# A change to a kernel

A Trainium2 kernel in raw Bass. Each change is traced through the code before it is run; then its result is given, and at the end why.

## The inputs

From the reference program:

~~~python
kernel_name = 'mk_macaron_d1_jaxref_r4_82be6f'
~~~

The reference program's inputs, by name, type and shape:

~~~text
L0_attn_x: float32 [16, 1024, 256]
L0_attn_W_qkv: float32 [256, 768]
L0_attn_b_qkv: float32 [768]
L0_attn_W_out: float32 [256, 256]
L0_attn_b_out: float32 [256]
L0_ffn_slot_init: float32 [64, 256]
L0_ffn_w1: float32 [512, 128]
L0_ffn_b1: float32 [128]
L0_ffn_w2: float32 [128, 64]
L0_ffn_b2: float32 [64]
L0_ffn_tau: float32 [1]
L0_ffn_Wih: float32 [768, 256]
L0_ffn_Whh: float32 [768, 256]
L0_ffn_bih: float32 [768]
L0_ffn_bhh: float32 [768]
L0_ffn_wq: float32 [256, 64]
L0_ffn_bq: float32 [64]
L0_ffn_wk: float32 [256, 64]
L0_ffn_bk: float32 [64]
L0_ffn_wv: float32 [256, 256]
L0_ffn_bv: float32 [256]
L0_ffn_ln_g: float32 [256]
L0_ffn_ln_b: float32 [256]
L0_ffn_wvp: float32 [256, 256]
L0_ffn_bvp: float32 [256]
L0_ffn_wo: float32 [256, 256]
L0_ffn_bo: float32 [256]
~~~

## The kernel

This version passes the check below. Parts that the changes do not touch are left out, as marked.

~~~python
from contextlib import ExitStack
import concourse.bass as bass
from concourse import mybir
F32 = mybir.dt.float32
BF16 = mybir.dt.bfloat16
ALU = mybir.AluOpType
ACT = mybir.ActivationFunctionType
AX = mybir.AxisListType
P = 128
HALF = 512
EPS = 1e-5
NEG = -3.0e38
# ... lines 13 to 25 left out
def build_setup(nc, ctx, d):
    D, F = d["L0_ffn_w1"].shape[0] // 2, d["L0_ffn_w1"].shape[1]
    S = d["L0_ffn_slot_init"].shape[0]
    G3 = d["L0_ffn_Wih"].shape[0]
    KT, MT = D // P, G3 // P
    c = Consts()
    c.D, c.F, c.S, c.G3, c.KT, c.MT = D, F, S, G3, KT, MT
    def sb(name, shape, dt=F32):
        return ctx.enter_context(nc.sbuf_tensor(name, shape, dt))
    c.ident = sb("ident", [P, P])
    c.ones = sb("ones", [P, P])
    c.neg_half = sb("neg_half", [P, 8])
# ... lines 38 to 41 left out
    c.wih_t = sb("wih_t", [P, KT, G3])
    c.gate_bias = sb("gate_bias", [P, MT])
    c.gh_t = sb("gh_t", [P, MT, S])
    c.slots_t = sb("slots_t", [P, KT, S])
    c.wq = sb("wq", [P, KT, S])
    c.wk = sb("wk", [P, KT, S])
    c.bq = sb("bq", [S, 1])
    c.bk = sb("bk", [S, 1])
    c.wv = sb("wv", [P, KT, D])
    c.bv = sb("bv", [P, D])
    c.ln_g = sb("ln_g", [P, KT])
    c.ln_b = sb("ln_b", [P, KT])
    c.wvp = sb("wvp", [P, KT, D])
    c.bvp = sb("bvp", [P, KT])
    c.wo = sb("wo", [P, KT, D])
    with ExitStack() as own:
        def tmp(name, shape, dt=F32):
            return own.enter_context(nc.sbuf_tensor(name, shape, dt))
        def sem(name):
            return ctx.enter_context(nc.semaphore(name))
# ... lines 62 to 78 left out
        ps = own.enter_context(nc.psum_tensor("ps_setup", [P, 8, HALF], F32))
# ... lines 80 to 161 left out
        def _(dve):
# ... lines 163 to 190 left out
            for m in range(MT):
                bias = both_bias if m < 2 * KT else hh_bias
# ... lines 193 to 197 left out
def build_ffn(nc, c, tag, x_in, x_out, bo):
    B, T, D = x_in.shape
    S, KT, MT, F = c.S, c.KT, c.MT, c.F
    TT = T // P
    NS = B * S
    PAIRS = B // 2
    R = 4
    def rows(t, b):
        return t[bass.ds(b, 1)].rearrange("a (p t) d -> (a p) t d", t=TT)
    with ExitStack() as ctx:
        def sb(name, shape, dt=F32, on=ctx):
            return on.enter_context(nc.sbuf_tensor(f"{tag}_{name}", shape, dt))
        def sem(name):
            sems.append(ctx.enter_context(nc.semaphore(f"{tag}_{name}")))
            return sems[-1]
        sems = []
        alpha_t = sb("alpha_t", [P, PAIRS, T])
        si_t = sb("si_t", [P, KT, NS])
        slot_out = sb("slot_out", [P, PAIRS, 2, D])
        with ExitStack() as own:
            x_ring = sb("x_ring", [P, R, TT, D + 1], F32, own)
            stats = sb("stats", [P, TT, 6], F32, own)
            mean_var = sb("mean_var", [P, TT, 2], F32, own)
            waited = sb("waited", [P, 1], F32, own)
            var_eps = sb("var_eps", [P, TT], F32, own)
            rstd = sb("rstd", [P, TT], F32, own)
# ... lines 224 to 281 left out
            def _(sp):
                for r in range(R):
                    sp.dma_start(x_ring[:, r, :, 0:D], rows(x_in, r)).then_inc(x_loaded[r], 16)
                def load(b, q, r, n):
                    if 2 <= n < B - 2:
                        sp.wait_ge(si_ready, b - 1)
                        sp.dma_start(x_ring[:, (r + 2) % R, :, 0:D], rows(x_in, b + 2)).then_inc(x_loaded[(r + 2) % R], 16)
                over_batches(sp, load)
            @block.gpsimd
            def _(pool):
                pool.memset(x_ring[:, :, :, D:D + 1], 1.0).then_inc(ones_set, 1)
                def rsqrt(b):
                    pool.wait_ge(var_ready, b + 1)
                    pool.tensor_tensor(rstd[:, :], var_eps[:, :], c.neg_half[:, 0:TT], ALU.pow).then_inc(rstd_ready, 1)
# ... lines 296 to 302 left out
            def _(dve):
                def statistics(b, r):
                    base = b * (2 * TT)
                    dve.wait_ge(x_loaded[r], b * (16 // R) + (16 - r * (16 // R)))
                    for t in range(TT):
                        dve.bn_stats(stats[:, t, :], x_ring[:, r, t, 0:D]).then_inc(stat_step, 1)
                    dve.wait_ge(stat_step, base + TT)
                    dve.memset(waited[:, :], 0.0)
                    for t in range(TT):
                        dve.bn_aggr(mean_var[:, t, :], stats[:, t, :]).then_inc(stat_step, 1)
                    dve.wait_ge(stat_step, base + 2 * TT)
                    dve.tensor_scalar(var_eps[:, :], mean_var[:, :, 1], EPS, None, ALU.add).then_inc(var_ready, 1)
                def normalise(b, r):
                    dve.wait_ge(rstd_ready, b + 1)
                    dve.scalar_tensor_tensor(shift[:, :], mean_var[:, :, 0], -1.0, rstd[:, :], ALU.mult,
                                             ALU.mult).then_inc(shift_set, 1)
# ... lines 319 to 322 left out
                def find_top(b):
                    dve.wait_ge(logit_ready, b + 1)
                    dve.tensor_tensor(logit[:, :, :], ps_logit[:, :, :], c.b2[:, :].unsqueeze(1).to_broadcast([P, TT, S]),
                                      ALU.add).then_inc(logit_taken, 1)
# ... lines 327 to 331 left out
                    dve.tensor_tensor(shifted[:, :, :], logit[:, :, :], top8[:, :, 0:1].to_broadcast([P, TT, S]),
                                      ALU.subtract).then_inc(shift_ready, 1)
# ... lines 334 to 336 left out
                def weigh(b, pair, r, n):
                    dve.wait_ge(top_step, b * (2 * TT) + 2 * TT)
                    dve.wait_ge(exp_done, b + 1)
                    dve.scalar_tensor_tensor(picked[:, :, :], rest[:, :, :], NEG, expd[:, :, :], ALU.is_equal,
                                             ALU.mult).then_inc(pick_step, 1)
                    dve.wait_ge(pick_step, b * 3 + 1)
                    dve.tensor_reduce(total[:, :], picked[:, :, :], AX.X, ALU.add).then_inc(pick_step, 1)
# ... lines 344 to 346 left out
                    if n >= R:
                        dve.wait_ge(at_ready, pair - 1)
                    dve.tensor_tensor(alpha[:, r // 2, :, r % 2, :], picked[:, :, :],
                                      inv_total[:, :].unsqueeze(2).to_broadcast([P, TT, S]),
                                      ALU.mult).then_inc(alpha_ready, 1)
                def divide(pairs, n):
                    dve.wait_ge(si_ready, pairs * 2)
                    dve.tensor_scalar(den_eps[:, :], ps_si[:, D:D + 1], 1e-8, None, ALU.add).then_inc(den_step, 1)
# ... lines 355 to 359 left out
                    dve.tensor_scalar(si_rows[:, :], ps_si[:, 0:D], den_inv[:, 0:1], None, ALU.mult).then_inc(si_taken, 1)
# ... lines 361 to 375 left out
            def _(pe):
                def turn_rows(b, r, n, fills):
                    for f in fills:
# ... lines 379 to 382 left out
                        for j in range(4):
                            k, t = divmod(4 * f + j, TT)
                            last = pe.transpose(ps_turn[:, f % 2, j * P:(j + 1) * P],
                                                x_ring[:, r, t, k * P:(k + 1) * P], c.ident[:, :])
                        last.then_inc(turned, 1)
                def hidden(b, n):
# ... lines 389 to 391 left out
                    for h in range(T // HALF):
                        for k in range(KT):
                            last = pe.matmul(ps_hid[:, h, :], c.w1[:, k, :], xn_t[:, k, h * HALF:(h + 1) * HALF],
# ... lines 395 to 403 left out
                def sum_tokens(b, pair, r, n, tiles):
                    e = r % 2
                    if tiles[0] == 0:
                        pe.wait_ge(alpha_ready, b + 1)
                        if n >= 2 and e == 0:
                            pe.wait_ge(si_taken, pair)
                    for t in tiles:
                        last = pe.matmul(ps_si[e * S:(e + 1) * S, 0:D + 1], alpha[:, r // 2, t, e, :], x_ring[:, r, t, :],
                                         start=(t == 0), stop=(t == TT - 1), skip_group_check=True)
                    if t == TT - 1:
                        last.then_inc(si_ready, 1)
                def turn_weights(pairs, r, n):
                    if n >= 5:
                        pe.wait_ge(si_t_ready, pairs - 1)
                    for t in range(TT):
                        last = pe.transpose(ps_at[:, t // 4, (t % 4) * P:(t % 4 + 1) * P],
                                            alpha[:, (r - 3) % R // 2, t].rearrange("p e s -> p (e s)"), c.ident[:, :])
                    last.then_inc(at_ready, 1)
                def turn_sums(pairs):
                    pe.wait_ge(at_taken, pairs - 1)
                    pe.wait_ge(si_taken, pairs - 1)
                    for k in range(KT):
                        last = pe.transpose(ps_at[:, 0, k * P:(k + 1) * P], si_rows[:, k * P:(k + 1) * P], c.ident[:, :])
# ... lines 427 to 449 left out
            def _(act):
                def normalise(b, r):
                    act.wait_ge(shift_set, b + 1)
                    for t in range(LOW, TT):
                        last = act.activation(x_ring[:, r, t, 0:D], x_ring[:, r, t, 0:D], ACT.Identity,
                                              bias=shift[:, t:t + 1], scale=rstd[:, t:t + 1])
                    last.then_inc(xn_high, 1)
                normalise(0, 0)
                def step(b, q, r, n):
                    flat = xn_t[:, :, :].rearrange("p k t -> p (k t)")
                    if n < B:
                        for f in range(FILLS):
                            act.wait_ge(turned, b * FILLS + (f + 1))
                            act.activation(flat[:, f * HALF:(f + 1) * HALF], ps_turn[:, f % 2, :],
                                           ACT.Identity).then_inc(turn_taken, 1)
                    if 1 <= n <= B:
                        act.wait_ge(shift_ready, b)
                        act.activation(expd[:, :, :], shifted[:, :, :], ACT.Exp).then_inc(exp_done, 1)
                    if n < B:
                        act.wait_ge(hid_ready, b + 1)
                        if n >= 1:
                            act.wait_ge(logit_ready, b)
                        act.activation(hid[:, :].rearrange("p (n h) -> p n h", n=2), ps_hid[:, :, :], ACT.Gelu,
                                       bias=c.hid_bias[:, 0:1]).then_inc(gelu_done, 1)
                    if n + 1 < B:
                        normalise(b + 1, (r + 1) % R)
                    pairs = pairs_of(q, r)
                    if n % 2 and 3 <= n <= B + 1:
                        act.wait_ge(at_ready, pairs)
                        act.activation(alpha_t[:, bass.ds(pairs - 1, 1), :].rearrange("p a (n h) -> p (a n) h", n=2),
                                       ps_at[:, :, :], ACT.Identity).then_inc(at_taken, 1)
                    if n % 2 == 0 and n >= 4:
                        act.wait_ge(si_turned, pairs - 1)
                        act.activation(si_t[:, :, bass.ds((pairs - 2) * P, P)],
# ... lines 484 to 489 stand in the diff
            cand = sb("cand", [P, KT, NS], F32, own)
            mix = sb("mix", [P, KT, NS], F32, own)
            mix_z = sb("mix_z", [P, KT, NS], F32, own)
# ... lines 493 to 499 stand in the diff
            s_sum = sb("s_sum", [P, PAIRS], F32, own)
            s_inv = sb("s_inv", [P, PAIRS], F32, own)
            attn = sb("attn", [P, PAIRS, P], F32, own)
            attn_t = sb("attn_t", [P, PAIRS, P], F32, own)
            stats = sb("y_stats", [P, PAIRS, 6], F32, own)
# ... lines 505 to 515 stand in the diff
            v_ready, v_taken = sem("v_ready"), sem("v_taken")
            score_ready, soft_step, soft_exp = sem("score_ready"), sem("soft_step"), sem("soft_exp")
            attn_zero, attn_ready = sem("attn_zero"), sem("attn_ready")
            attn_turned, attn_taken = sem("attn_turned"), sem("attn_taken")
            y_ready, y_step = sem("y_ready"), sem("y_step")
            y_var, y_rstd, yhat_ready = sem("y_var"), sem("y_rstd"), sem("yhat_ready")
            y_turned, yt_ready = sem("y_turned"), sem("yt_ready")
            val_ready, val_taken = sem("val_ready"), sem("val_taken")
            out_ready, out_taken = sem("out_ready"), sem("out_taken")
# ... lines 525 to 530 stand in the diff
                return ap.rearrange("p (n h) -> p n h", h=HALF)
            @block.tensor
            def _(pe):
                def project(n, weights, moving, rows_out=P):
                    for h in range(NH):
                        for k in range(KT):
# ... lines 537 to 587 stand in the diff
                                         start=(k == 0), stop=(k == KT - 1))
                    if pair % 2:
                        last.then_inc(out_ready, 1)
            @block.vector
            def _(dve):
                def per_batch(ap):
                    return ap.unsqueeze(1).to_broadcast([P, B, S])
                def by_batch(ap):
                    return ap.rearrange("p (b s) -> p b s", s=S)
# ... lines 597 to 641 stand in the diff
                    rows_h = slice(h * S, (h + 1) * S)
# ... lines 643 to 665 stand in the diff
                    dve.wait_ge(out_ready, g + 1)
                    for h in range(2):
                        rows_h = slice(h * S, (h + 1) * S)
                        dve.tensor_tensor(slot_out[rows_h, 2 * g:2 * g + 2, h, :],
                                          ps[rows_h, 4 + g, :].rearrange("p (a d) -> p a d", d=D),
                                          b_out[rows_h, :].unsqueeze(1).to_broadcast([S, 2, D]),
                                          ALU.add).then_inc(out_taken, 1)
                dve.wait_ge(out_taken, PAIRS)
# ... lines 674 to 711 stand in the diff
            def over_pairs(eng, step):
                step(0, True)
                with eng.Fori(1, PAIRS // RP, 1) as q:
                    step(q, False)
            @block.sync
# ... lines 717 to 726 stand in the diff
                def step(q, first):
                    for r in range(RP):
                        for t in range(TT):
                            if not (first and r == 0):
                                pe.wait_ge(added, q * (RP * TT) + ((r - 1) * TT + t + 1))
                            pe.matmul(ps[:, t].rearrange("p e d -> p (e d)"),
                                      alpha_t[:, bass.ds(q * RP + r, 1), t * P:(t + 1) * P].rearrange("p a n -> p (a n)"),
                                      slot_out[:, bass.ds(q * RP + r, 1), :, :].rearrange("p a e d -> p (a e d)"),
                                      start=True, stop=True).then_inc(mixed, 1)
                over_pairs(pe, step)
            @block.vector
            def _(dve):
                def step(q, first):
                    for r in range(RP):
# ... lines 741 to 747 stand in the diff
            def _(act):
                def step(q, first):
# ... lines 750 to 756 stand in the diff
        clear(nc, sems)
def build_attention(nc, c, x_in, x_out, w_qkv, b_qkv, w_out, b_out):
    B, T, D = x_in.shape
    KT, TT = D // P, T // P
    H, DH = 16, D // 16
    GH = 4
    NG = H // GH
    CHUNKS = T // HALF
    GU = GH * TT * CHUNKS
    BU = NG * GU
    AHEAD = GU + 16
    NQ = 4
    Q_PARTS, K_PARTS = (0, 0, 1, 0, 2, 1), (0, 1, 0, 2, 0, 1)
    SR = len(Q_PARTS) * DH
    PREP = 3
    B0 = 2
    QK_AT = [76, GU + 54, 2 * GU + 33, 3 * GU + 33]
    X_AT = 93
    V_AT = [70, 86, 2 * GU + 8, 2 * GU + 14]
    RATE = {"turn_x": 4, "qk": 2 * NG, "v": NG, "turn_max": NG, "turn_o": TT, "turn_ctx": TT, "project": TT}
    def jobs(b):
        out = []
        for qt in range(TT):
            out += [(6 + 8 * qt, "turn_o", TT * (b - 1) + qt), (11 + 8 * qt, "turn_ctx", TT * (b - 1) + qt),
                    (16 + 8 * qt, "project", TT * (b - 1) + qt)]
# ... lines 782 to 785 left out
        out += [(at, "v", NG * b + 2 + i) for i, at in enumerate(V_AT)]
# ... lines 787 to 796 left out
    bank_of = {(kind, n % RATE[kind]): 6 + i % 2 for i, (_, kind, n) in enumerate(jobs(B0))}
# ... lines 798 to 801 left out
    for s in range(TT + 2):
        closing += [(s, kind, TT * (B - 1) + s - lag) for lag, kind in enumerate(("turn_o", "turn_ctx", "project"))
                    if 0 <= s - lag < TT]
    before = {}
    holder = {}
    for _, kind, n in opening + [j for b in range(B) for j in body_jobs(b)] + closing:
        bank = bank_of[kind, n % RATE[kind]]
        before[kind, n] = holder.get(bank)
        holder[bank] = (kind, n)
    with ExitStack() as ctx:
        def sb(name, shape, dt=F32):
            return ctx.enter_context(nc.sbuf_tensor(f"attn_{name}", shape, dt))
        def sem(name):
            sems.append(ctx.enter_context(nc.semaphore(f"attn_{name}")))
            return sems[-1]
# ... lines 817 to 826 left out
        stats = sb("stats", [P, TT, 6])
        mean_var = sb("mean_var", [P, TT, 2])
        waited, pool_waited = sb("waited", [P, 1]), sb("pool_waited", [P, 1])
        var_eps = sb("var_eps", [P, TT])
        rstd = sb("rstd", [P, TT])
# ... lines 832 to 838 left out
        probs = sb("probs", [P, NQ, GH, HALF])
# ... lines 840 to 849 left out
        ps = ctx.enter_context(nc.psum_tensor("attn_ps", [P, 8, HALF], F32))
# ... lines 851 to 865 left out
        stored = sem("stored")
# ... lines 867 to 884 left out
        def rows(t, b, b0, ahead=0):
            at = b if isinstance(b, int) else b[1]
            return t[bass.ds(at + ahead, 1)].rearrange("a (p t) d -> (a p) t d", t=TT)
        @block.sync
        def _(sp):
            sp.dma_start(x_ln[:, :, :], rows(x_in, 0, 0)).then_inc(x_loaded, 16)
            sp.dma_start(w_raw, w_qkv[:, 0:2 * D].rearrange("(k p) n -> p k n", p=P)).then_inc(w_raw_loaded, 16)
            sp.dma_start(w_v[:, :, :], w_qkv[:, 2 * D:3 * D].rearrange("(k p) n -> p k n", p=P)).then_inc(weights_loaded, 16)
            sp.dma_start(w_o[:, :, :], w_out.rearrange("(k p) n -> p k n", p=P)).then_inc(weights_loaded, 16)
            sp.dma_start(b_v[:, :], b_qkv[2 * D:3 * D].partition_broadcast(P)).then_inc(weights_loaded, 16)
            sp.dma_start(b_o[:, :], b_out.partition_broadcast(P)).then_inc(weights_loaded, 16)
            for i in range(2):
                for g in range(NG):
                    src = b_qkv[i * D + g * GH * DH:i * D + (g + 1) * GH * DH].rearrange("(h d o) -> d h o", h=GH, o=1)
                    sp.dma_start(b_qk[i * 64:i * 64 + 64, g:g + 1], src).then_inc(weights_loaded, 16)
            def lay_out(b, b0, G):
                g = G % NG
                wait(sp, part3_ready, b, NG, G + 1)
                wait(sp, part1_ready, b, 2 * NG, 2 * G + 2)
                for dst, order, half in ((q_rows, Q_PARTS, 0), (k_rows, K_PARTS, 1)):
                    for i, part in enumerate(order):
                        sp.dma_start(dst[i * DH:(i + 1) * DH, g, :, :],
                                     parts[half * 64:half * 64 + 64, part, :]).then_inc(rows_loaded[g], 16)
            def max_rows(b, b0, G):
                wait(sp, max_parts_ready, b, NG, G + 1)
                for i in range(3):
                    sp.dma_start(q_rows[SR + i:SR + i + 1, G % NG, :, :],
# ... lines 912 to 915 left out
            def body(b, b0):
                if b0 < B - 1:
                    wait(sp, ready["turn_x"], b, 4, 4 * (b0 + 1))
                    sp.dma_start(x_ln[:, :, :], rows(x_in, b, b0, 1)).then_inc(x_loaded, 16)
                for g in range(NG):
                    G = NG * b0 + g
                    if G + 1 < NG * B:
                        max_rows(b, b0, G + 1)
                    if g == 0:
                        if b0 > 0:
                            wait(sp, taken["project"], b, TT, TT * b0)
                            sp.dma_start(rows(x_out, b, b0, -1), x_res[:, :, :]).then_inc(stored, 16)
                            wait(sp, stored, b, 16, 16 * b0)
                        sp.dma_start(x_res[:, :, :], rows(x_in, b, b0)).then_inc(res_loaded, 16)
# ... lines 930 to 932 left out
            sp.wait_ge(taken["project"], TT * B)
            sp.dma_start(rows(x_out, B - 1, B - 1), x_res[:, :, :]).then_inc(stored, 16)
            sp.wait_ge(stored, 16 * B)
        @block.gpsimd
        def _(pool):
            pool.memset(v_ones[:, :, :, :, :], 1.0).then_inc(v_filled, 1)
            def split(b, b0, G):
                wait(pool, qk_whole, b, 2 * NG, 2 * G + 2)
                wait(pool, part1_ready, b, 2 * NG, 2 * G + 2)
                pool.tensor_tensor(qk_rest[:, :], qk[:, :], parts[:, 0, :], ALU.subtract).then_inc(rest_ready, 1)
                wait(pool, part2_ready, b, 2 * NG, 2 * G + 2)
                pool.tensor_tensor(parts[:, 2, :], qk_rest[:, :], parts[:, 1, :], ALU.subtract).then_inc(part3_ready, 1)
            def rsqrt(b, b0, n):
                wait(pool, var_ready, b, 1, n + 1)
                pool.tensor_tensor(rstd[:, :], var_eps[:, :], c.neg_half[:, 0:TT], ALU.pow).then_inc(rstd_ready, 1)
            def split_max(b, b0, G):
# ... lines 949 to 951 left out
                pool.tensor_tensor(pool_waited[:, :], c.ones[:, 0:1], c.ones[:, 0:1], ALU.mult)
                pool.tensor_copy(max_parts[:, 0, :], max_whole[:, :]).then_inc(max_split, 1)
                wait(pool, max_split, b, 3 * NG, 3 * G + 1)
                pool.tensor_tensor(max_rest[:, :], max_whole[:, :], max_parts[:, 0, :], ALU.subtract).then_inc(max_split, 1)
                wait(pool, max_split, b, 3 * NG, 3 * G + 2)
                pool.tensor_tensor(pool_waited[:, :], c.ones[:, 0:1], c.ones[:, 0:1], ALU.mult)
                pool.tensor_copy(max_parts[:, 1, :], max_rest[:, :]).then_inc(max_split, 1)
                wait(pool, max_split, b, 3 * NG, 3 * G + 3)
                pool.tensor_tensor(max_parts[:, 2, :], max_rest[:, :], max_parts[:, 1, :],
                                   ALU.subtract).then_inc(max_parts_ready, 1)
# ... lines 962 to 988 left out
        def _(dve):
# ... lines 990 to 1010 left out
            def values(b, b0, n, i):
                pair, half = n % NG // 2, n % 2
                bank = ps[:, bank_of["v", n % NG], :].rearrange("p (t g h d) -> p t g h d", t=TT // 2, g=2, h=GH)
                if i == 0:
                    wait(dve, ready["v"], b, NG, n + 1)
                g = 2 * pair + i
                bias = b_v[:, g * 64:(g + 1) * 64].rearrange("p (h d) -> p h d", h=GH)
                last = dve.tensor_tensor(v_ones[:, g, half * (TT // 2):(half + 1) * (TT // 2), :, 0:DH], bank[:, :, i],
                                         bias.unsqueeze(1).to_broadcast([P, TT // 2, GH, DH]), ALU.add)
                if i == 1:
                    last.then_inc(taken["v"], 1)
# ... lines 1022 to 1044 left out
                dve.tensor_tensor(x_res[:, qt, :], ps[:, bank_of["project", qt], 0:D], x_res[:, qt, :],
                                  ALU.add).then_inc(taken["project"], 1)
# ... lines 1047 to 1094 left out
        def _(pe):
            def small(b, b0, kind, n):
# ... lines 1097 to 1107 left out
                elif kind == "qk":
                    G, half = divmod(n, 2)
# ... lines 1110 to 1113 left out
                elif kind == "v":
                    pair, half = n % NG // 2, n % 2
# ... lines 1116 to 1139 left out
            def max_tile(b, b0, v):
                G, w = divmod(v, GU)
                h, t, half = w // (TT * CHUNKS), w // CHUNKS % TT, w % CHUNKS
# ... lines 1143 to 1148 left out
            def score_tile(b, b0, u):
                G, w = divmod(u, GU)
                half, kt, h = w // (TT * GH), w // GH % TT, w % GH
# ... lines 1152 to 1157 left out
            def pv(b, b0, quad, piece):
                window, kt = divmod(quad, TT)
                G = window // CHUNKS
# ... lines 1161 to 1166 left out
                cols = slice(piece * HALF // 2, (piece + 1) * HALF // 2)
                for h in range(GH):
                    last = pe.matmul(ps[32 * h:32 * h + 32, 5, cols], v_ones[:, G % NG, kt, h, :],
                                     probs[:, quad % NQ, h, cols], start=(kt == 0 and piece == 0), stop=(kt == TT - 1),
                                     skip_group_check=True)
# ... lines 1172 to 1203 left out
        def _(act):
# ... lines 1205 to 1209 left out
            def take_qk(b, b0, n):
                G, half = divmod(n, 2)
                g = G % NG
                cols = slice(half * HALF, (half + 1) * HALF)
# ... lines 1214 to 1217 left out
            def first_part(b, b0, n):
                G, half = divmod(n, 2)
                g = G % NG
                cols = slice(half * HALF, (half + 1) * HALF)
# ... lines 1222 to 1225 left out
            def second_part(b, b0, G, half):
                cols = slice(half * HALF, (half + 1) * HALF)
# ... lines 1228 to 1239 left out
            def take_o(b, b0, window):
                wait(act, pv_done, b, BU // 4, TT * (window + 1))
                g, half = window // CHUNKS % NG, window % CHUNKS
# ... lines 1243 to 1308 left out
~~~

## The check

Each version is built for the chip and then run in the instruction-level simulator with its race detector on. The run must end, and the outputs must be finite and agree with the reference within bounds. A version can fail by a data race, a semaphore race, a deadlock, NaN or inf, wrong values, a read of memory that it has not written, or a refusal by the build. The simulator fills memory that was never written with NaN and refuses most reads of bytes that still belong to an earlier tile.

## Change 1, to the kernel above

~~~diff
--- before.py
+++ after.py
@@ -484,6 +484,9 @@
                                        ps_at[:, 0, 0:D].rearrange("p (k s) -> p k s", k=KT),
                                        ACT.Identity).then_inc(si_t_ready, 1)
                 over_batches(act, step)
+        RP = 4
+        x_early = sb("x_early", [P, RP // 2, 2, TT, D])
+        back_loaded = [sem(f"back_loaded{r}") for r in range(RP)]
         with ExitStack() as own:
             gates = sb("gates", [P, 2 * KT, NS], F32, own)
             pre = sb("pre", [P, KT, NS], F32, own)
@@ -493,7 +496,6 @@
             new_t = sb("new_t", [P, KT, NS], F32, own)
             q_t = sb("q_t", [S, NS], F32, own)
             k_t = sb("k_t", [S, NS], F32, own)
-            v_sb = sb("v_sb", [P, PAIRS, D], F32, own)
             s_max = sb("s_max", [P, PAIRS], F32, own)
             s_shift = sb("s_shift", [P, PAIRS, S], F32, own)
             s_exp = sb("s_exp", [P, PAIRS, S], F32, own)
@@ -505,11 +507,12 @@
             mean_var = sb("y_mean_var", [P, PAIRS, 2], F32, own)
             var_eps = sb("y_var_eps", [P, PAIRS], F32, own)
             rstd = sb("y_rstd", [P, PAIRS], F32, own)
-            y_hat = sb("y_hat", [P, PAIRS, D], F32, own)
             b_out = sb("b_out", [P, D], F32, own)
             y_t, val_t = pre, mix
+            v_sb = mix_z[:, :, :].rearrange("p k n -> p (k n)").rearrange("p (a d) -> p a d", d=D)
+            y_hat = cand[:, :, :].rearrange("p k n -> p (k n)").rearrange("p (a d) -> p a d", d=D)
             ps = own.enter_context(nc.psum_tensor(f"{tag}_ps_slot", [P, 8, HALF], F32))
-            gi_ready, gate_sum = sem("gi_ready"), sem("gate_sum")
+            gi_ready, gate_taken = sem("gi_ready"), sem("gate_taken")
             tanh_done, gate_ready = sem("tanh_done"), sem("gate_ready")
             cand_step, cand_ready, mix_step = sem("cand_step"), sem("cand_ready"), sem("mix_step")
             qk_ready, qk_taken = sem("qk_ready"), sem("qk_taken")
@@ -525,6 +528,8 @@
             b_out_loaded, out_zero = sem("b_out_loaded"), sem("out_zero")
             block = own.enter_context(nc.Block())
             NH = NS // HALF
+            QP = PAIRS // 2
+            GATES = [m for k in range(KT) for m in (k, 2 * KT + k, KT + k)]
             def pair_banks(n):
                 return ps[:, 2 * (n % 4):2 * (n % 4) + NH, :]
             def cols(ap):
@@ -537,51 +542,72 @@
                             last = pe.matmul(ps[0:rows_out, 2 * (n % 4) + h, :], weights(k),
                                              moving[:, k, h * HALF:(h + 1) * HALF], start=(k == 0), stop=(k == KT - 1))
                     return last
-                for m in range(MT):
-                    if m >= 4:
-                        pe.wait_ge(gate_sum, m - 3)
-                    project(m, lambda k: c.wih_t[:, k, m * P:(m + 1) * P], si_t).then_inc(gi_ready, 1)
-                pe.wait_ge(mix_step, 3 * KT)
-                project(2, lambda k: c.wq[:, k, :], new_t, S).then_inc(qk_ready, 1)
-                project(3, lambda k: c.wk[:, k, :], new_t, S).then_inc(qk_ready, 1)
-                for pair in range(PAIRS):
-                    for k in range(KT):
-                        last = pe.matmul(ps[:, pair // 2, (pair % 2) * D:(pair % 2 + 1) * D],
-                                         new_t[:, k, pair * P:(pair + 1) * P], c.wv[:, k, :],
-                                         start=(k == 0), stop=(k == KT - 1))
-                    if pair % 2:
-                        last.then_inc(v_ready, 1)
+                for n, m in enumerate(GATES):
+                    if n >= 4:
+                        pe.wait_ge(gate_taken, n - 3)
+                    project(n, lambda k: c.wih_t[:, k, m * P:(m + 1) * P], si_t).then_inc(gi_ready, 1)
+                pe.wait_ge(gate_taken, MT)
+                for k in range(KT):
+                    pe.wait_ge(mix_step, 3 * k + 3)
+                    for n, weights in enumerate((c.wq, c.wk)):
+                        for h in range(NH):
+                            last = pe.matmul(ps[0:S, 4 + 2 * n + h, :], weights[:, k, :],
+                                             new_t[:, k, h * HALF:(h + 1) * HALF], start=(k == 0), stop=(k == KT - 1))
+                        if k == KT - 1:
+                            last.then_inc(qk_ready, 1)
+                def values(g):
+                    for pair in (2 * g, 2 * g + 1):
+                        for k in range(KT):
+                            last = pe.matmul(ps[:, g, (pair % 2) * D:(pair % 2 + 1) * D],
+                                             new_t[:, k, pair * P:(pair + 1) * P], c.wv[:, k, :],
+                                             start=(k == 0), stop=(k == KT - 1))
+                    last.then_inc(v_ready, 1)
+                values(0)
+                values(1)
                 pe.wait_ge(qk_taken, 2)
                 for b in range(B):
                     half = b % 2 * S
                     last = pe.matmul(ps[half:half + S, 4, b // 2 * S:(b // 2 + 1) * S], q_t[:, b * S:(b + 1) * S],
                                      k_t[:, b * S:(b + 1) * S], start=True, stop=True)
                 last.then_inc(score_ready, 1)
+                values(2)
+                values(3)
+                y = [ps[:, pair // 2, (pair % 2) * D:(pair % 2 + 1) * D] for pair in range(PAIRS)]
+                for pair in range(PAIRS):
+                    if pair % 2 == 0:
+                        pe.wait_ge(v_taken, pair // 2 + 1)
+                    for k in range(KT):
+                        pe.matmul(y[pair][:, k * P:(k + 1) * P], new_t[:, k, pair * P:(pair + 1) * P], c.ident[:, :],
+                                  start=True, stop=False, skip_group_check=True)
                 pe.wait_ge(attn_ready, 2)
                 for pair in range(PAIRS):
                     last = pe.transpose(ps[:, 6 + pair // 4, (pair % 4) * P:(pair % 4 + 1) * P], attn[:, pair, :],
                                         c.ident[:, :])
-                last.then_inc(attn_turned, 1)
-                pe.wait_ge(attn_taken, 1)
-                pe.wait_ge(v_taken, PAIRS // 2)
+                    if pair % 4 == 3:
+                        last.then_inc(attn_turned, 1)
                 for pair in range(PAIRS):
-                    y = ps[:, pair // 2, (pair % 2) * D:(pair % 2 + 1) * D]
-                    pe.matmul(y, attn_t[:, pair, :], v_sb[:, pair, :], start=True, stop=True)
+                    if pair % 4 == 0:
+                        pe.wait_ge(attn_taken, pair // 4 + 1)
+                    pe.matmul(y[pair], attn_t[:, pair, :], v_sb[:, pair, :], start=False, stop=True,
+                              skip_group_check=True).then_inc(y_ready, 1)
+                pe.wait_ge(attn_taken, 2)
+                for half in range(2):
+                    pe.wait_ge(yhat_ready, half + 1)
                     for k in range(KT):
-                        last = pe.matmul(y[:, k * P:(k + 1) * P], new_t[:, k, pair * P:(pair + 1) * P], c.ident[:, :],
-                                         start=False, stop=True, skip_group_check=True)
-                    last.then_inc(y_ready, 1)
-                pe.wait_ge(yhat_ready, 1)
-                for k in range(KT):
-                    for pair in range(PAIRS):
-                        last = pe.transpose(ps[:, 4 + 2 * k + pair // 4, (pair % 4) * P:(pair % 4 + 1) * P],
-                                            y_hat[:, pair, k * P:(k + 1) * P], c.ident[:, :])
-                    last.then_inc(y_turned, 1)
-                pe.wait_ge(yt_ready, KT)
-                for m in range(KT):
-                    project(m, lambda k: c.wvp[:, k, m * P:(m + 1) * P], y_t).then_inc(val_ready, 1)
-                pe.wait_ge(val_taken, KT)
+                        for i in range(QP):
+                            last = pe.transpose(ps[:, 4 + 2 * half + k, i * P:(i + 1) * P],
+                                                y_hat[:, QP * half + i, k * P:(k + 1) * P], c.ident[:, :])
+                        last.then_inc(y_turned, 1)
+                for half in range(2):
+                    pe.wait_ge(yt_ready, KT * (half + 1))
+                    for m in range(KT):
+                        for k in range(KT):
+                            last = pe.matmul(ps[:, 2 * half + m, :], c.wvp[:, k, m * P:(m + 1) * P],
+                                             y_t[:, k, half * HALF:(half + 1) * HALF], start=(k == 0), stop=(k == KT - 1))
+                        last.then_inc(val_ready, 1)
                 for pair in range(PAIRS):
+                    if pair % QP == 0:
+                        pe.wait_ge(val_taken, KT * (pair // QP + 1))
                     for k in range(KT):
                         last = pe.matmul(ps[:, 4 + pair // 2, (pair % 2) * D:(pair % 2 + 1) * D],
                                          val_t[:, k, pair * P:(pair + 1) * P], c.wo[:, k, :],
@@ -597,45 +623,52 @@
                 def banks_by_batch(n):
                     return pair_banks(n).rearrange("p n (b s) -> p (n b) s", s=S)
                 dve.memset(attn[:, :, :], 0.0).then_inc(attn_zero, 1)
-                for m in range(2 * KT):
-                    dve.wait_ge(gi_ready, m + 1)
-                    dve.tensor_tensor(by_batch(gates[:, m, :]), banks_by_batch(m), per_batch(c.gh_t[:, m, :]),
-                                      ALU.add).then_inc(gate_sum, 1)
-                for m in range(2 * KT):
-                    dve.wait_ge(tanh_done, m + 1)
+                def gate(n, m):
+                    dve.wait_ge(gi_ready, n + 1)
+                    dve.tensor_tensor(by_batch(gates[:, m, :]), banks_by_batch(n), per_batch(c.gh_t[:, m, :]),
+                                      ALU.add).then_inc(gate_taken, 1)
+                def squash(m, count):
+                    dve.wait_ge(tanh_done, count)
                     dve.tensor_scalar(gates[:, m, :], gates[:, m, :], 0.5, 0.5, ALU.mult, ALU.add).then_inc(gate_ready, 1)
                 for k in range(KT):
                     m = 2 * KT + k
-                    dve.wait_ge(gate_ready, k + 1)
+                    gate(3 * k, k)
+                    squash(k, 2 * k + 1)
+                    dve.wait_ge(gate_ready, 2 * k + 1)
                     dve.tensor_tensor(by_batch(pre[:, k, :]), by_batch(gates[:, k, :]), per_batch(c.gh_t[:, m, :]),
                                       ALU.mult).then_inc(cand_step, 1)
-                    dve.wait_ge(gi_ready, m + 1)
-                    dve.wait_ge(cand_step, 2 * k + 1)
-                    dve.scalar_tensor_tensor(cols(pre[:, k, :]), pair_banks(m), c.gate_bias[:, m:m + 1],
-                                             cols(pre[:, k, :]), ALU.add, ALU.add).then_inc(cand_step, 1)
-                dve.wait_ge(gate_ready, 2 * KT)
-                for k in range(KT):
+                    dve.wait_ge(gi_ready, 3 * k + 2)
+                    dve.wait_ge(cand_step, k + 1)
+                    dve.scalar_tensor_tensor(cols(pre[:, k, :]), pair_banks(3 * k + 1), c.gate_bias[:, m:m + 1],
+                                             cols(pre[:, k, :]), ALU.add, ALU.add).then_inc(gate_taken, 1)
+                    gate(3 * k + 2, KT + k)
                     old = per_batch(c.slots_t[:, k, :])
                     dve.wait_ge(cand_ready, k + 1)
                     dve.tensor_tensor(by_batch(mix[:, k, :]), old, by_batch(cand[:, k, :]), ALU.subtract).then_inc(mix_step, 1)
+                    squash(KT + k, 2 * k + 2)
+                    dve.wait_ge(gate_ready, 2 * k + 2)
                     dve.wait_ge(mix_step, 3 * k + 1)
                     dve.tensor_tensor(mix_z[:, k, :], mix[:, k, :], gates[:, KT + k, :], ALU.mult).then_inc(mix_step, 1)
                     dve.wait_ge(mix_step, 3 * k + 2)
                     dve.tensor_tensor(new_t[:, k, :], mix_z[:, k, :], cand[:, k, :], ALU.add).then_inc(mix_step, 1)
-                for g in range(PAIRS // 2):
+                def take_values(g):
                     dve.wait_ge(v_ready, g + 1)
                     dve.tensor_tensor(v_sb[:, 2 * g:2 * g + 2, :], ps[:, g, :].rearrange("p (a d) -> p a d", d=D),
                                       c.bv[:, :].unsqueeze(1).to_broadcast([P, 2, D]), ALU.add).then_inc(v_taken, 1)
+                take_values(0)
+                take_values(1)
                 scores = ps[:, 4, :].rearrange("p (a s) -> p a s", s=S)
                 dve.wait_ge(score_ready, 1)
                 dve.tensor_reduce(s_max[:, :], scores, AX.X, ALU.max).then_inc(soft_step, 1)
                 dve.wait_ge(soft_step, 1)
                 dve.tensor_tensor(s_shift[:, :, :], scores, s_max[:, :].unsqueeze(2).to_broadcast([P, PAIRS, S]),
                                   ALU.subtract).then_inc(soft_step, 1)
+                take_values(2)
                 dve.wait_ge(soft_exp, 1)
                 dve.tensor_reduce(s_sum[:, :], s_exp[:, :, :], AX.X, ALU.add).then_inc(soft_step, 1)
                 dve.wait_ge(soft_step, 3)
                 dve.reciprocal(s_inv[:, :], s_sum[:, :]).then_inc(soft_step, 1)
+                take_values(3)
                 dve.wait_ge(soft_step, 4)
                 dve.wait_ge(attn_zero, 1)
                 for h in range(2):
@@ -643,23 +676,28 @@
                     dve.tensor_tensor(attn[rows_h, :, rows_h], s_exp[rows_h, :, :],
                                       s_inv[rows_h, :].unsqueeze(2).to_broadcast([S, PAIRS, S]),
                                       ALU.mult).then_inc(attn_ready, 1)
-                dve.wait_ge(attn_turned, 1)
-                dve.tensor_copy(attn_t[:, :, :].rearrange("p a s -> p (a s)").rearrange("p (n h) -> p n h", h=HALF),
-                                ps[:, 6:8, :]).then_inc(attn_taken, 1)
-                dve.wait_ge(y_ready, PAIRS)
+                for half in range(2):
+                    dve.wait_ge(attn_turned, half + 1)
+                    dve.tensor_copy(attn_t[:, QP * half:QP * (half + 1), :].rearrange("p a s -> p (a s)"),
+                                    ps[:, 6 + half, :]).then_inc(attn_taken, 1)
                 y_rows = ps[:, 0:PAIRS // 2, :].rearrange("p n (a d) -> p (n a) d", d=D)
-                for a in range(PAIRS):
-                    dve.bn_stats(stats[:, a, :], y_rows[:, a, :]).then_inc(y_step, 1)
-                dve.wait_ge(y_step, PAIRS)
-                for a in range(PAIRS):
-                    dve.bn_aggr(mean_var[:, a, :], stats[:, a, :]).then_inc(y_step, 1)
-                dve.wait_ge(y_step, 2 * PAIRS)
-                dve.tensor_scalar(var_eps[:, :], mean_var[:, :, 1], EPS, None, ALU.add).then_inc(y_var, 1)
-                dve.wait_ge(y_rstd, 1)
-                for a in range(PAIRS):
-                    last = dve.tensor_scalar(y_hat[:, a, :], y_rows[:, a, :], mean_var[:, a, 0:1], rstd[:, a:a + 1],
-                                             ALU.subtract, ALU.mult)
-                last.then_inc(yhat_ready, 1)
+                for half in range(2):
+                    mine = range(QP * half, QP * (half + 1))
+                    for a in mine:
+                        dve.wait_ge(y_ready, a + 1)
+                        dve.bn_stats(stats[:, a, :], y_rows[:, a, :]).then_inc(y_step, 1)
+                    dve.wait_ge(y_step, (2 * half + 1) * QP)
+                    for a in mine:
+                        dve.bn_aggr(mean_var[:, a, :], stats[:, a, :]).then_inc(y_step, 1)
+                    dve.wait_ge(y_step, (2 * half + 2) * QP)
+                    part = slice(QP * half, QP * (half + 1))
+                    dve.tensor_scalar(var_eps[:, part], mean_var[:, part, 1], EPS, None, ALU.add).then_inc(y_var, 1)
+                for half in range(2):
+                    dve.wait_ge(y_rstd, half + 1)
+                    for a in range(QP * half, QP * (half + 1)):
+                        last = dve.tensor_scalar(y_hat[:, a, :], y_rows[:, a, :], mean_var[:, a, 0:1], rstd[:, a:a + 1],
+                                                 ALU.subtract, ALU.mult)
+                    last.then_inc(yhat_ready, 1)
                 dve.wait_ge(b_out_loaded, 16)
                 dve.wait_ge(out_zero, 1)
                 for g in range(PAIRS // 2):
@@ -674,38 +712,49 @@
             @block.sync
             def _(sp):
                 sp.dma_start(b_out[:, :], bo.partition_broadcast(P)).then_inc(b_out_loaded, 16)
+                for r in range(RP // 2):
+                    for e in range(2):
+                        sp.dma_start(x_early[:, r, e], rows(x_in, 2 * r + e)).then_inc(back_loaded[r], 16)
+                for r in range(RP // 2):
+                    sp.wait_ge(back_loaded[r], 32)
             @block.gpsimd
             def _(pool):
                 pool.memset(slot_out[:, :, :, :], 0.0).then_inc(out_zero, 1)
-                pool.wait_ge(y_var, 1)
-                pool.tensor_tensor(rstd[:, :], var_eps[:, :], c.neg_half[:, 0:PAIRS], ALU.pow).then_inc(y_rstd, 1)
+                for half in range(2):
+                    part = slice(QP * half, QP * (half + 1))
+                    pool.wait_ge(y_var, half + 1)
+                    pool.tensor_tensor(rstd[:, part], var_eps[:, part], c.neg_half[:, 0:QP], ALU.pow).then_inc(y_rstd, 1)
             @block.scalar
             def _(act):
-                for m in range(2 * KT):
-                    act.wait_ge(gate_sum, m + 1)
-                    act.activation(gates[:, m, :], gates[:, m, :], ACT.Tanh, scale=0.5).then_inc(tanh_done, 1)
                 for k in range(KT):
-                    act.wait_ge(cand_step, 2 * k + 2)
+                    act.wait_ge(gate_taken, 3 * k + 1)
+                    act.activation(gates[:, k, :], gates[:, k, :], ACT.Tanh, scale=0.5).then_inc(tanh_done, 1)
+                    act.wait_ge(gate_taken, 3 * k + 2)
                     act.activation(cand[:, k, :], pre[:, k, :], ACT.Tanh).then_inc(cand_ready, 1)
+                    act.wait_ge(gate_taken, 3 * k + 3)
+                    act.activation(gates[:, KT + k, :], gates[:, KT + k, :], ACT.Tanh, scale=0.5).then_inc(tanh_done, 1)
                 for n, (dst, bias) in enumerate(((q_t, c.bq), (k_t, c.bk))):
                     act.wait_ge(qk_ready, n + 1)
                     act.activation(cols(dst[:, :]), ps[0:S, 4 + 2 * n:6 + 2 * n, :], ACT.Identity,
                                    bias=bias[:, 0:1]).then_inc(qk_taken, 1)
                 act.wait_ge(soft_step, 2)
                 act.activation(s_exp[:, :, :], s_shift[:, :, :], ACT.Exp, scale=float(S) ** -0.5).then_inc(soft_exp, 1)
-                for k in range(KT):
-                    act.wait_ge(y_turned, k + 1)
-                    act.activation(cols(y_t[:, k, :]), ps[:, 4 + 2 * k:6 + 2 * k, :], ACT.Identity,
-                                   bias=c.ln_b[:, k:k + 1], scale=c.ln_g[:, k:k + 1]).then_inc(yt_ready, 1)
-                for m in range(KT):
-                    act.wait_ge(val_ready, m + 1)
-                    act.activation(cols(val_t[:, m, :]), pair_banks(m), ACT.Identity,
-                                   bias=c.bvp[:, m:m + 1]).then_inc(val_taken, 1)
+                for half in range(2):
+                    here = slice(half * HALF, (half + 1) * HALF)
+                    for k in range(KT):
+                        act.wait_ge(y_turned, KT * half + k + 1)
+                        act.activation(y_t[:, k, here], ps[:, 4 + 2 * half + k, :], ACT.Identity,
+                                       bias=c.ln_b[:, k:k + 1], scale=c.ln_g[:, k:k + 1]).then_inc(yt_ready, 1)
+                for half in range(2):
+                    here = slice(half * HALF, (half + 1) * HALF)
+                    for m in range(KT):
+                        act.wait_ge(val_ready, KT * half + m + 1)
+                        act.activation(val_t[:, m, here], ps[:, 2 * half + m, :], ACT.Identity,
+                                       bias=c.bvp[:, m:m + 1]).then_inc(val_taken, 1)
         with ExitStack() as own:
-            RP = 4
-            xc = sb("xc", [P, RP, 2, TT, D], F32, own)
+            x_late = sb("x_late", [P, RP // 2, 2, TT, D], F32, own)
+            xc = [t[:, i] for t in (x_early, x_late) for i in range(RP // 2)]
             ps = own.enter_context(nc.psum_tensor(f"{tag}_ps_back", [P, TT, 2, D], F32))
-            back_loaded = [sem(f"back_loaded{r}") for r in range(RP)]
             stored = [sem(f"stored{r}") for r in range(RP)]
             mixed, added = sem("mixed"), sem("added")
             block = own.enter_context(nc.Block())
@@ -717,10 +766,12 @@
             def _(sp):
                 def step(q, first):
                     for r in range(RP):
+                        if first and r < RP // 2:
+                            continue
                         if not first:
                             sp.wait_ge(stored[r], q * 32)
                         for e in range(2):
-                            sp.dma_start(xc[:, r, e], rows(x_in, q * (2 * RP) + (2 * r + e))).then_inc(back_loaded[r], 16)
+                            sp.dma_start(xc[r][:, e], rows(x_in, q * (2 * RP) + (2 * r + e))).then_inc(back_loaded[r], 16)
                 over_pairs(sp, step)
             @block.tensor
             def _(pe):
@@ -741,7 +792,7 @@
                         dve.wait_ge(back_loaded[r], q * 32 + 32)
                         for t in range(TT):
                             dve.wait_ge(mixed, q * (RP * TT) + (r * TT + t + 1))
-                            dve.scalar_tensor_tensor(xc[:, r, :, t, :], ps[:, t], 0.5, xc[:, r, :, t, :], ALU.mult,
+                            dve.scalar_tensor_tensor(xc[r][:, :, t, :], ps[:, t], 0.5, xc[r][:, :, t, :], ALU.mult,
                                                      ALU.add).then_inc(added, 1)
                 over_pairs(dve, step)
             @block.scalar
@@ -750,7 +801,7 @@
                     for r in range(RP):
                         act.wait_ge(added, q * (RP * TT) + (r + 1) * TT)
                         for e in range(2):
-                            act.dma_start(rows(x_out, q * (2 * RP) + (2 * r + e)), xc[:, r, e]).then_inc(stored[r], 16)
+                            act.dma_start(rows(x_out, q * (2 * RP) + (2 * r + e)), xc[r][:, e]).then_inc(stored[r], 16)
                 over_pairs(act, step)
                 for r in range(RP):
                     act.wait_ge(stored[r], PAIRS // RP * 32)
~~~

### Trace

1. The diff, hunk by hunk:
 - `x_early` [P,2,2,TT,D] is new, in the outer `ctx`, and the four `back_loaded` semaphores are made before the slot phase.
 - `v_sb` and `y_hat` lose their own tensors and become views of `mix_z` and `cand`.
 - `gate_sum` becomes `gate_taken`; `QP` and `GATES` are new.
 - PE gates are reordered. q/k are accumulated k by k in banks 4 to 7. `values(g)` uses bank g. The residual product by `c.ident` is issued before the attention product in banks 0 to 3. `attn_turned` and the later stages are split into halves; `y_ready` still steps once per pair.
 - DVE, Pool and ACT follow those halves.
 - The back phase uses `x_late` and a list `xc`, and skips the first loads of r=0,1.

2. Sizes. `ps_back` [P,TT,2,D] and the "p (n h)" views with n=2 fit TT=8, D=256, KT=2, MT=6, S=64, B=16, PAIRS=8, NS=1024, NH=2, QP=4. `x_early` adds 2·2·8·256·4 = 32 KiB per partition and the two views give back 16 KiB. The printed slot-phase tensors come to about 77 KiB, with 88 KiB in `ctx`. Some constants are left out, so the total cannot be formed exactly. The printed part leaves about 40 KiB of the 208 KiB for constants, of which about 17 KiB are printed. No space fault shows.

3. Do the gates keep their counts? `GATES` is 0,4,2,1,5,3. Products n=0..5 use bank pairs 0-1, 2-3, 4-5, 6-7, 0-1, 2-3. PE waits `gate_taken` 1 before n=4 and 2 before n=5. DVE increments in the order gate(0,0), the `scalar_tensor_tensor` on `pair_banks(1)`, gate(2,2), gate(3,1), `pair_banks(4)`, gate(5,3), so the counts 1 to 6 match n+1.
 ACT for k=0 waits 1, 2, 3 and gives `tanh_done` 1, `cand_ready` 1, `tanh_done` 2. For k=1 it waits 4, 5, 6 and gives 3, 2, 4. DVE's `squash` calls wait 1, 2, 3, 4 in that order, and `gate_ready` waits are 1, 2, 3, 4. `cand_step` waits are 1 and 2; `mix_step` waits are 1, 2 then 4, 5. No cycle: each DVE wait on ACT is met by ACT work whose input DVE has already issued, and each on PE by a product that waits only for `gate_taken` counts DVE has already issued. Closed.

4. q and k. `pe.wait_ge(gate_taken, MT)` frees all banks. k=0 waits `mix_step` 3, k=1 waits 6. Four banks each hold one open group, so each `start` clears only its own bank. `qk_ready` reaches 1 after banks 4,5 and 2 after banks 6,7, and ACT reads exactly those. Closed.

5. The views. `mix_z` is last read for `new_t[:, 1]`, which increments `mix_step` to 6. `values(0)` follows that wait, and DVE's write of `v_sb` waits `v_ready`, so the old read is complete. `cand` has the same last reader, and `y_hat` is written after `y_rstd`, far down the same chain. `mix` as `val_t` and `pre` as `y_t` stay apart from them. Closed.

6. Scores and values. Scores overwrite bank 4 after `qk_taken` 2. `values(2)` and `values(3)` use banks 2 and 3, last taken at `gate_taken` 6. DVE's `take_values(2)` and `take_values(3)` wait 3 and 4, and PE reaches those increments without needing the softmax. No deadlock.

7. The new residual. Is it still there when the attention product is added? Bank 0 holds pairs 0 and 1. For each k, `pe.matmul(y[pair][:, k * P:(k + 1) * P], ..., start=True, stop=False, skip_group_check=True)` runs.
 The Trainium skill's PSUM page states that a first matmul clears the written-bits of the whole 2 KiB bank over the quadrants it writes, not merely its columns. In bank 0:
 - pair 0, k=0 sets columns 0-127;
 - pair 0, k=1 clears them and sets 128-255;
 - pair 1, k=0 clears and sets 256-383;
 - pair 1, k=1 clears and sets 384-511.
 Only 384-511 remain set.
 The attention product has `start=False` over 256 columns. For pair 0 all bits are clear, so it overwrites and the residual is lost. For pair 1 it overwrites 256-383 and adds only in 384-511. The same happens in banks 1 to 3. The old code issued the attention product first over all 256 columns, then added with `start=False`. The passing `pv` also relies on the bank-wide clear, with `start=(kt == 0 and piece == 0)`. Finite but wrong values follow if the run reaches the comparison.

8. Is each `y` bank free of PE when DVE reads it? PE issues `pe.matmul(y[pair], attn_t..., start=False ...).then_inc(y_ready, 1)` for every pair. DVE issues `dve.wait_ge(y_ready, a + 1)` and then `dve.bn_stats(stats[:, a, :], y_rows[:, a, :])`.
 For a=0 the wait is met at 1, when pair 0 is done. Pair 1's matmul then writes bank 0, columns 256-511, on all 128 partitions. DVE reads bank 0, columns 0-255, on the same partitions. Between pairs 0 and 1 PE has no wait: it waits only at `pair % 4 == 0`. Nothing orders that write against the read.
 The same holds for a=2 with pair 3, a=4 with pair 5 and a=6 with pair 7. The old code waited `y_ready` PAIRS first; `v_ready` and `out_ready` still step once per bank.

9. Could timing hide it? After `attn_taken` 1, DVE copies the second half from bank 7 while PE starts pair 0, so an early bank might slip by. Once DVE catches up, it wakes at the completion of an even pair exactly as PE runs the odd pair of the same bank. For a=2 or a=4 the two meet. The skill's PSUM page says a PE write and a VectorE read on one bank and quadrant collide even at disjoint columns, and that reads then return wrong data. This is a bank conflict with no ordering edge.

10. The rest of the slot phase. `y_step` waits are 4, 8, 12, 16, matching four statistics and four aggregates per half. Transposes of `y_hat` use banks 4,5 then 6,7, after `attn_taken` 2. Values use banks 0,1 then 2,3, after both `yhat_ready` counts. Output banks 4 to 7 follow `yt_ready` 4. `val_taken` 2 covers pairs 0-3 and 4 covers pairs 4-7. Closed.

11. The back phase. Two loads put each of `back_loaded[0]` and `back_loaded[1]` at 32, awaited by sp inside the slot block; DVE's first wait is 32. In trip q=1, sp waits `stored[r]` 32 and loads to 64, and DVE waits 64. r=2,3 load normally in the first trip. `xc[r][:, e]` is [P,TT,D], and `xc[r][:, :, t, :]` is [P,2,D], as before. Closed.

12. Weighing. Two faults stand. The bank-wide clears of step 7 give wrong values on every schedule, but show only when outputs are compared. The unordered PE write and DVE read of one PSUM bank in step 8 are met during the run, with the detector on, before any comparison. The forecast is a failure by a PSUM bank conflict first, with wrong values behind it if the detector looks only at overlapping bytes.

Verdict before the run: it fails with a data race (chance of passing: 4 in 100).

### Result

The version failed with a data race.

~~~text
PsumBankConflict: PSUM bank conflict (core 0): DVE READ(ffn1_ps_slot) and the earlier PE WRITE(ffn1_ps_slot) both use PSUM bank 0, partitions 0-31, and nothing orders them: the earlier instruction is PE instruction #786 and engine DVE is only synchronized with PE instructions through #785.
Prior Instruction I-2336 :  PE Matmult out=[dt.float32@ffn1_ps_slot_set+256:[[4096, 128], [1, 256]]] in=[dt.float32@ffn1_mix_z_set+256:[[2048, 128], [1, 256]], dt.float32@ffn1_attn_t_set+128:[[1024, 128], [1, 128]]] start_tensor_calc=False stop_tensor_calc=True tile_size=(128, 128) tile_position=(0, 0)  update:S[ffn1_y_ready]++1
Current Instruction I-2459 : DVE BNStats wait:S[ffn1_y_ready]>=1 out=[dt.float32@ffn1_y_stats_set:[[48, 128], [1, 6]]] in=[dt.float32@ffn1_ps_slot_set:[[4096, 128], [1, 256]]]  update:S[ffn1_y_step]++1
~~~

## Trying a fix

Step 8 found this conflict: PE #786, with output offset 256, is pair 1 in bank 0, while `BNStats` woke at `y_ready` 1, set by #785. A count per completed bank is needed. Step 7's repeated clears also need mending, with one `start` per bank before its other residual writes.

~~~diff
--- before.py
+++ after.py
@@ -579,5 +579,5 @@
                     for k in range(KT):
                         pe.matmul(y[pair][:, k * P:(k + 1) * P], new_t[:, k, pair * P:(pair + 1) * P], c.ident[:, :],
-                                  start=True, stop=False, skip_group_check=True)
+                                  start=(pair % 2 == 0 and k == 0), stop=False, skip_group_check=True)
                 pe.wait_ge(attn_ready, 2)
                 for pair in range(PAIRS):
@@ -589,6 +589,8 @@
                     if pair % 4 == 0:
                         pe.wait_ge(attn_taken, pair // 4 + 1)
-                    pe.matmul(y[pair], attn_t[:, pair, :], v_sb[:, pair, :], start=False, stop=True,
-                              skip_group_check=True).then_inc(y_ready, 1)
+                    last = pe.matmul(y[pair], attn_t[:, pair, :], v_sb[:, pair, :], start=False, stop=True,
+                                     skip_group_check=True)
+                    if pair % 2:
+                        last.then_inc(y_ready, 1)
                 pe.wait_ge(attn_taken, 2)
                 for half in range(2):
@@ -685,5 +687,5 @@
                     mine = range(QP * half, QP * (half + 1))
                     for a in mine:
-                        dve.wait_ge(y_ready, a + 1)
+                        dve.wait_ge(y_ready, a // 2 + 1)
                         dve.bn_stats(stats[:, a, :], y_rows[:, a, :]).then_inc(y_step, 1)
                     dve.wait_ge(y_step, (2 * half + 1) * QP)
~~~

The count now rises to 4, and DVE waits 1, 1, 2, 2, 3, 3, 4, 4, so each bank is finished before its statistics. PE then writes only later banks. One clear per bank makes the other residual writes overwrite clear bits and leaves all 512 columns set for the attention sum. No space or wait cycle is added. The remaining risk is a later fault in the halves or back phase that the stopped run never reached. Chance of passing: 90 in 100.

The patched version passed the check.

The run confirms that the three hunks together pass the check. They make two changes, the `start` flag and the count per bank; neither was tried alone, and the patched version was not run on a chip. It cures the order fault by counting finished banks. The signal per pair is given up, and with it the overlap of an even pair's statistics with the odd pair's product. The halves and the early residual stay. The printed lines show no other place to mend.

## Why change 1 failed

The deciding rule is the PSUM page's: a TensorE write and a VectorE read in one bank and quadrant must be ordered even where their columns differ. Before the change `dve.wait_ge(y_ready, PAIRS)` supplied that order.

A chip would be harmed if the two accesses overlap: by the same page that raises `PSUM_COLLISION`, and the reader mostly gets wrong data.

The second fault rests on that page's zero region: each `start=True` clears the written-bits of the whole bank. No run compared outputs with it in place.

The trace in hindsight. The forecast was right, and step 8 decided it. Step 7 found a second real fault, the bank-wide clear, and the patched version changes that `start` flag. The results do not settle step 7 by themselves, since the failing run ended before a comparison and the flag was not tried alone. Step 9's doubt, that timing might hide the conflict, is settled for the checker, which reports the missing order at a=0. Step 2 rests partly on left-out constants; the build did not refuse the kernel, and the patched version passed with the same tensors. The closed counts of steps 3 to 6, 10 and 11 hold in that run.

To carry over. When a wait on a whole set of matmuls is split into per-item waits, check how many items share a PSUM bank and quadrant: each write there must be ordered before or after the read, even where it goes to other columns. Waiting for the bank's last write, as here, is one way. When accumulation groups sharing a bank are reordered so that they are open at once, check that no later `start` in that bank and quadrant clears the written-bits of a group that has still to add.
